# A change to a kernel

A Trainium2 kernel in raw Bass. Each change is traced through the code before it is run; then its result is given, and at the end why.

## The inputs

The reference program's inputs, by name, type and shape:

~~~text
L0_attn_x: float32 [8, 1024, 256]
L0_attn_W_in: float32 [256, 512]
L0_attn_b_in: float32 [512]
L0_attn_conv_w: float32 [256, 1, 4]
L0_attn_conv_b: float32 [256]
L0_attn_W_bc: float32 [256, 32]
L0_attn_b_bc: float32 [32]
L0_attn_W_dt: float32 [256, 256]
L0_attn_b_dt: float32 [256]
L0_attn_A_log: float32 [256, 16]
L0_attn_D: float32 [256]
L0_attn_W_out: float32 [256, 256]
L0_attn_b_out: float32 [256]
L0_attn_ln_g: float32 [256]
L0_attn_ln_b: float32 [256]
L0_ffn_ln_g: float32 [256]
L0_ffn_ln_b: float32 [256]
L0_ffn_aw1: float32 [256, 1024]
L0_ffn_ab1: float32 [1024]
L0_ffn_aw2: float32 [1024, 256]
L0_ffn_ab2: float32 [256]
L0_ffn_gate_w: float32 [256, 6]
L0_ffn_gate_b: float32 [6]
L0_ffn_ew1: float32 [6, 256, 512]
L0_ffn_eb1: float32 [6, 512]
L0_ffn_ew2: float32 [6, 512, 256]
L0_ffn_eb2: float32 [6, 256]
L0_ffn_gens: float32 [4, 256, 256]
L0_ffn_gc_w: float32 [512, 1]
L0_ffn_gc_b: float32 [1]
L0_c: float32 [8, 256]
L0_wmod: float32 [256, 1536]
~~~

## The kernel

This version passes the check below. Parts that the changes do not touch are left out, as marked.

~~~python
import concourse.bass as bass
from concourse import mybir
from contextlib import ExitStack
from math import factorial
f32 = mybir.dt.float32
f16 = mybir.dt.float16
bf16 = mybir.dt.bfloat16
ALU = mybir.AluOpType
ACT = mybir.ActivationFunctionType
AX = mybir.AxisListType.X
def build_adaln_mamba_moe(nc, a, out):
    NB, T, D = a["L0_attn_x"].shape
    NS = a["L0_attn_A_log"].shape[1]
    NE, _, H = a["L0_ffn_ew1"].shape
    HA = a["L0_ffn_aw1"].shape[1]
    P = 128
    KD = D // P
    CH = 512
    NT = CH // P
    CPB = T // CH
    NC = NB * CPB
    TAPS = a["L0_attn_conv_w"].shape[2]
    MA = HA // P
    ME = H // P
    MT = MA + NE * ME
    NOUT = NT + NE * NT
    D1 = D + 1
    RING = 6
    WS = 64.0
    EPS = 1e-5
    SQUARINGS = 4
    TAYLOR = 12
    NROT = a["L0_ffn_gens"].shape[0]
    assert CPB == 2 and KD == 2 and NT == 4 and NS == 16 and ME == 4 and MA == 8
    ctx = ExitStack()
    with ctx:
        def sb(name, shape, dt=f32):
            return ctx.enter_context(nc.sbuf_tensor(name, shape, dt))
        def pb(name, shape=(P, 512), dt=f32):
            return ctx.enter_context(nc.psum_tensor(name, list(shape), dt))
        def sem(name):
            return ctx.enter_context(nc.semaphore(name))
# ... lines 43 to 46 left out
        w1h = sb("w1h", [P, KD, MT * P], f16)
        w1l = sb("w1l", [P, KD, MT * P], f16)
        w2 = sb("w2", [P, MT, D1])
        gate_w = sb("gate_w", [P, KD, NE])
        b1 = sb("b1", [P, MT])
        b_in = sb("b_in", [P, 4])
        b_gh = sb("b_gh", [P, KD])
# ... lines 54 to 56 left out
        b_bc = sb("b_bc", [P, 1])
# ... lines 58 to 64 left out
        ab2_bc = sb("ab2_bc", [P, D1])
        gate_b_bc = sb("gate_b_bc", [P, NE])
        gcb_half = sb("gcb_half", [P, 1])
        eb2r = sb("eb2r", [NE, D1])
        ident = sb("ident", [P, P])
        sel = sb("sel", [P, 2 * NS], bf16)
        before = sb("before", [P, NE, NE])
        after = sb("after", [P, NE, NE])
        neg_half = sb("neg_half", [P, NT])
        eps = sb("eps", [P, NT])
        spare = sb("spare", [P, 1])
        ring = sb("ring", [P, RING, KD, CH])
        u = sb("u", [P, KD, CH])
        xin = sb("xin", [P, NT, D])
        xr = sb("xr", [P, 2, NT, D])
        res = sb("res", [P, NT, D])
# ... lines 81 to 83 left out
        th = sb("th", [P, KD, CH])
        sg = sb("sg", [P, KD, CH])
        bcs = sb("bcs", [P, 2, CH], bf16)
        bcf = sb("bcf", [P, CH])
        dt = sb("dt", [P, KD, CH])
        dtx = sb("dtx", [P, 2, KD, CH])
        xnT = sb("xnT", [P, KD, CH])
        xnh = sb("xnh", [P, KD, CH], f16)
        xnl = sb("xnl", [P, KD, CH], f16)
        rows = sb("rows", [P, 5, D])
        gb_fin = sb("gb_fin", [P, D])
        hid = sb("hid", [P, 2, ME, CH])
        ab = sb("ab", [P, NT, D1])
        na = sb("na", [P, NT, D1])
        y = sb("y", [P, KD, CH])
        state = sb("state", [P, NS, KD])
        st_f = sb("st_f", [P, NT, 6]); mv_f = sb("mv_f", [P, NT, 2]); rs_f = sb("rs_f", [P, NT])
        st_b = sb("st_b", [P, NT, 6]); mv_b = sb("mv_b", [P, NT, 2]); rs_b = sb("rs_b", [P, NT])
        lg = sb("lg", [P, NT, NE]); lgm = sb("lgm", [P, NT, 1]); lgs = sb("lgs", [P, NT, 1])
        rk = sb("rk", [P, NT, NE, NE]); rk2 = sb("rk2", [P, NT, NE, NE]); rsum = sb("rsum", [P, NT, NE])
        wE = sb("wE", [P, NT, NE])
        wT = bcf[0:NE, :]
        zs = sb("zs", [P, NT, 1])
        gt = sb("gt", [P, NT, 1])
        bcp = [pb(f"bcp{i}") for i in range(3)]
        hp = [pb(f"hp{i}") for i in range(2)]
        ep = [pb(f"ep{i}") for i in range(2)]
        misc = pb("misc")
# ... lines 112 to 117 left out
        s_ex_pe = sem("s_ex_pe"); s_ex_v = sem("s_ex_v"); s_ex_a = sem("s_ex_a"); s_v0 = sem("s_v0"); s_ex_q = sem("s_ex_q")
        s_v_pe = sem("s_v_pe"); s_v_ev = sem("s_v_ev")
        s_rt_pe = sem("s_rt_pe"); s_rt_ev = sem("s_rt_ev"); s_r_pe = sem("s_r_pe"); s_r_ev = sem("s_r_ev")
        s_aw = sem("s_aw")
        s_x_in = sem("s_x_in"); s_xr_in = [sem(f"s_xr_in{q}") for q in range(2)]; s_rows_in = sem("s_rows_in"); s_gbf_in = sem("s_gbf_in")
        s_out = sem("s_out")
        s_f_stat = sem("s_f_stat"); s_f_rstd = sem("s_f_rstd"); s_f_hat = sem("s_f_hat"); s_f_t = sem("s_f_t")
# ... lines 125 to 129 left out
        s_hc = sem("s_hc"); s_y = sem("s_y"); s_yinit = sem("s_yinit"); s_y2 = sem("s_y2")
        s_o_pe = sem("s_o_pe"); s_res = sem("s_res"); s_b_stat = sem("s_b_stat"); s_b_rstd = sem("s_b_rstd")
        s_b_hat = sem("s_b_hat"); s_x1 = sem("s_x1"); s_h2 = sem("s_h2"); s_base = sem("s_base")
        s_x_t = sem("s_x_t"); s_xn = sem("s_xn"); s_xnl = sem("s_xnl")
        s_lg_pe = sem("s_lg_pe"); s_rt = sem("s_rt"); s_rexp = sem("s_rexp"); s_w = sem("s_w")
        s_wt_pe = sem("s_wt_pe"); s_wt = sem("s_wt"); s_n_pe = sem("s_n_pe"); s_na = sem("s_na")
        s_hid = sem("s_hid"); s_gelu = sem("s_gelu"); s_eo = sem("s_eo"); s_eo_ev = sem("s_eo_ev")
        s_zs = sem("s_zs"); s_gate = sem("s_gate"); s_wsum = sem("s_wsum"); s_gth4 = sem("s_gth4"); s_mix = sem("s_mix"); s_fin = sem("s_fin")
        rows_dram = nc.dram_tensor("mod_rows", (NB, 5 * D), f32, kind="Internal").ap()
        PLACE = [[n % RING for n in range(NS)], [4, 5, 0, 1, 2, 3, 4, 5, 0, 1, 4, 5, 2, 3, 4, 5]]
        def place_before(q, n):
            return next(m for m in range(n - 1, -NS - 1, -1) if PLACE[q if m >= 0 else 1 - q][m % NS] == PLACE[q][n])
        def on(c):
            return not isinstance(c, int) or 0 <= c < NC
        def wait(eng, s, value):
            if not isinstance(value, int) or value > 0:
                eng.wait_ge(s, value)
# ... lines 147 to 162 left out
        LOOP = True
        LOOP0, LOOP1 = 2, (NC - 2) // 2
        MISC = [("logits", -2, s_rt, 5, 1), ("o0", -1, s_res, 2, 1), ("o1", -1, s_res, 2, 2),
# ... lines 166 to 169 left out
        MISC_AT = {m[0]: i for i, m in enumerate(MISC)}
        def misc_free(eng, use, s):
            for back in range(1, 3 * len(MISC)):
                i = MISC_AT[use] - back
                steps_ago = -(i // len(MISC))
                _, delta, done, per, idx = MISC[i % len(MISC)]
                c = s - steps_ago + delta
                if on(c):
                    eng.wait_ge(done, per * c + idx)
                    return
# ... lines 180 to 182 left out
        def xm(i, slot):
            n = i * 6 + slot
            return (w1f + [hidf])[n // 8][:, n % 8, :].rearrange("p (k c) -> p k c", k=KD)
        eye = xnT[:, 0, :].rearrange("p (k c) -> p k c", k=KD)
        ex_bank = [hp[0], hp[1], ep[0], ep[1]]
        ROUNDS = [("T", 0, 0, 1), ("P", 1, 0, 2), ("P", 2, 1, 3), ("P", 1, 2, 4), ("P", 3, 4, 4), ("P", 3, 4, 4),
                  ("P", 3, 4, 4)]
        V_ROUNDS = (3, 4, 5, 6)
# ... lines 191 to 193 left out
        def round_taken(rd, i):
            by_v = rd in V_ROUNDS
            return (s_ex_v if by_v else s_ex_a), NROT * sum((q in V_ROUNDS) == by_v for q in range(rd)) + i + 1
        def setup_round(s, n):
            if s == -1 and n % 2 == 0:
                return n // 2
            if s == 0 and n % 2 == 0 and 8 + n // 2 < len(ROUNDS):
                return 8 + n // 2
            return None
        assert len(ROUNDS) == 16
        PAIRS = (MT - MA) // 2
# ... lines 205 to 213 left out
        prow2 = sg[0:NB, 0, 0:D]
        sign = sg[0:NB, 1, 0:2 * D].rearrange("p (r c) -> p r c", r=2)
        aw_tmp = res
        g1_bc = na[:, 2, 0:D]
        eb2T = na[:, 3, 0:KD * NE].rearrange("p (k e) -> p k e", k=KD)
        V = [ab[:, 0:KD, :], na[:, 0:KD, :]]
        rT = [hid[:, 1, i, :].rearrange("p (t k c) -> p t k c", t=2, k=KD) for i in range(2)]
        c_tay = [1.0 / factorial(j) for j in range(TAYLOR + 1)]
        SC = 2.0 ** -SQUARINGS
        W1_SLOT0 = 5
        def tok(c_half, b):
            return lambda t: t[b, c_half * CH:(c_half + 1) * CH, :].rearrange("(t p) d -> p t d", p=P)
        block = ctx.enter_context(nc.Block())
        @block.sync
        def _(sp):
            X = a["L0_attn_x"]
            n_mod = [0]
            def ld(s, dst, src):
                sp.dma_start(dst, src).then_inc(s, 16)
            colk = lambda v: v.rearrange("(k p) -> p k", p=P)
            with nc.allow_non_contiguous_dma(reason="small parameters, once"):
# ... lines 235 to 266 left out
                ld(s_ld_ffn, V[0][:, :, D:D1], a["L0_ffn_gc_w"][D:2 * D, :].rearrange("(k p) o -> p k o", p=P))
                for k in range(KD):
                    ld(s_ld_ffn, eb2T[:, k, :], a["L0_ffn_eb2"][:, k * P:(k + 1) * P].rearrange("e p -> p e"))
                ld(s_ld_ffn, w2[:, 0:MA, 0:D], a["L0_ffn_aw2"].rearrange("(m p) d -> p m d", p=P))
                for e in range(NE):
                    ld(s_ld_ffn, w2[:, MA + e * ME:MA + (e + 1) * ME, 0:D],
                       a["L0_ffn_ew2"][e].rearrange("(m p) d -> p m d", p=P))
# ... lines 274 to 280 left out
            def load_piece(j):
                src = a["L0_ffn_aw1"][:, j * H:(j + 1) * H] if j < 2 else a["L0_ffn_ew1"][j - 2]
                sp.dma_start(stage[j % 2], src.rearrange("(k p) n -> p k n", p=P)).then_inc(s_ld_stage[j % 2], 16)
            def step(it, r):
                s = 2 * it + r
                batch = lambda d: it + (r + d) // 2
                par = lambda d: (r + d) % 2
                if on(s - 1):
                    wait(sp, s_fin, 2 * (s - 2))
                    sp.dma_start(xr[:, par(-1), :, :], tok(par(-1), batch(-1))(X)).then_inc(s_xr_in[par(-1)], 16)
                if isinstance(s, int) and s == 1:
                    sp.wait_ge(s_v_ev, 2 * NROT)
                    load_piece(0)
                    load_piece(1)
                if on(s - 3) and r == 0 and on(s - 2):
                    wait(sp, s_fin, 2 * (s - 2))
                    sp.dma_start(gb_fin[:], rows_dram[batch(-2), 4 * D:5 * D].partition_broadcast(P))\
                        .then_inc(s_gbf_in, 16)
                if on(s + 2):
                    wait(sp, s_f_t, 2 * (s + 2))
                    sp.dma_start(xin[:], tok(par(2), batch(2))(X)).then_inc(s_x_in, 16)
                if isinstance(s, int) and s == 1:
                    for j in range(2, MT // ME):
                        sp.wait_ge(s_hi, j - 1)
                        sp.wait_ge(s_lo, j - 1)
                        load_piece(j)
                if r == 0 and on(s - 1) and on(s):
                    wait(sp, s_base, 2 * (s - 1) + 2)
                    sp.dma_start(rows[:], rows_dram[batch(0), :].partition_broadcast(P)
                                 .rearrange("p (r c) -> p r c", r=5)).then_inc(s_rows_in, 16)
            run_steps(sp, step)
        N_LD_MOD = 16 * (1 + KD + 2)
        N_LD_ATTN = 16 * (2 + 8 + 8)
        N_LD_FFN = 16 * (10 + KD + 1 + NE)
        @block.gpsimd
        def _(g):
            G = nc.gpsimd
# ... lines 318 to 335 left out
            def rstd(mv, rs, ready, value, done, per_c):
                g.wait_ge(ready, value)
                G.tensor_tensor(rs[:], mv[:, :, 1], eps[:], ALU.add).then_inc(done, 1)
                g.wait_ge(done, per_c + 1)
                G.tensor_tensor(rs[:], rs[:], neg_half[:], ALU.pow).then_inc(done, 1)
            tmp_rows = xnT[:, :, :].rearrange("p k c -> p (k c)").rearrange("p (t d) -> p t d", t=NT)
            def row(r):
                return rows[:, r:r + 1, :].to_broadcast([P, NT, D])
            g.wait_ge(s_ld_attn, N_LD_ATTN)
            g.wait_ge(s_rows_out, 32)
            def step(it, r):
                s = 2 * it + r
                par = lambda d: (r + d) % 2
                for n in range(NS):
# ... lines 350 to 366 left out
                        else:
                            g.wait_ge(s_y, i)
                        G.tensor_tensor(y[:], y[:], ring[:, PLACE[par(0)][n], :, :], ALU.add).then_inc(s_y, 1)
                    if n == 0 and on(s + 1):
                        rstd(mv_f, rs_f, s_f_stat, 8 * (s + 1) + 8, s_f_rstd, 2 * (s + 1))
                    if n == 2 and on(s - 3):
                        c = s - 3
# ... lines 374 to 380 left out
                    if on(s - 1):
                        c = s - 1
                        X = xr[:, par(-1), :, :]
# ... lines 384 to 421 left out
        def _(pe):
            M = nc.tensor.matmul
            TR = nc.tensor.transpose
# ... lines 425 to 467 left out
            R = V[NROT % 2]
            def fold_round(j):
# ... lines 470 to 473 left out
                    last.then_inc(s_r_pe, 1)
                if j < PAIRS:
                    if j == 1:
                        pe.wait_ge(s_r_ev, 1)
                    if j >= 2:
                        pe.wait_ge(s_rt_ev, j - 1)
                    for t in range(2):
# ... lines 481 to 484 left out
                if j >= 1:
                    jj = j - 1
                    pe.wait_ge(s_rt_ev, jj + 1)
                    for t in range(2):
                        if jj >= 1:
                            pe.wait_ge(s_r_ev, 2 * (jj - 1) + t + 2)
                        for k in range(KD):
                            last = M(ep[t][:, 0:D1], rT[jj % 2][:, t, k, :], R[:, k, :], start=(k == 0), stop=(k == KD - 1))
                        last.then_inc(s_r_pe, 1)
            def setup(s, n):
                rd = setup_round(s, n)
                if rd is not None:
                    exp_round(rd)
                if s == 1 and n < NROT:
                    chain_round(n)
                if s == 1 and n >= NROT - 1:
                    fold_round(n - NROT + 1)
# ... lines 502 to 504 left out
            def spread(c, n, j, q):
                i = 2 * n + j
                prev = i - 3 if i >= 3 else {0: 30, 1: 31, 2: 29}[i] - 2 * NS
                wait(pe, s_hc if prev % 2 else s_dbx, NS * c + prev // 2 + 1)
                M(bcp[i % 3][:], sel[:, j * NS + n:j * NS + n + 1].to_broadcast([P, P]), bcs[:, q, :],
                  start=True, stop=True).then_inc(s_bb, 1)
            def step(it, r):
# ... lines 512 to 589 left out
                def second(o):
                    j0, nk, t = (0, MA, o) if o < NT else (2 + (o - NT) // NT, ME, (o - NT) % NT)
                    wait(pe, s_eo_ev, NOUT * m + o - 1)
                    if o == 0 and isinstance(m, int) and m == 0:
                        pe.wait_ge(s_aw, 6)
                        pe.wait_ge(s_r_ev, MT - MA + 1)
                    pe.wait_ge(s_gelu, MT * m + ME * j0 + nk)
                    for kk in range(nk):
                        last = M(ep[o % 2][:, 0:D1], hid[:, (j0 + kk // ME) % 2, kk % ME, t * P:(t + 1) * P],
                                 w2[:, ME * j0 + kk, :], start=(kk == 0), stop=(kk == nk - 1))
                    last.then_inc(s_eo, 1)
                before_main = {0: ["logits"], 1: ["o0"], 2: ["o1"], 3: ["t0"], 4: ["wt"], 5: ["n0"], 6: ["n3"],
                               7: ["g0"], 8: ["g1"], 10: ["bc"], 12: ["d0"], 14: ["x0"]}
                amid = {3: ["t1"], 4: ["j0"], 5: ["n1"], 6: ["j1"], 12: ["d1"], 14: ["x1"]}
                at_end = {5: ["n2"]}
                def smalls(uses):
                    for use in uses:
                        if on(s + MISC[MISC_AT[use]][1]):
                            small(use)
# ... lines 609 to 640 left out
        def _(act):
            A = nc.scalar.activation
# ... lines 643 to 651 left out
            def setup(s, n):
# ... lines 653 to 660 left out
                if s == 0 and n == 0:
                    act.wait_ge(s_ld_ffn, N_LD_FFN)
                    A(gcb_half[:], gcb_half[:], ACT.Copy, scale=0.5).then_inc(s_par_a, 1)
                if s == 1 and n < NROT:
                    for m in range(KD):
                        act.wait_ge(s_v_pe, 2 * n + m + 1)
                        A(V[(n + 1) % 2][:, m, :], ep[m][:, 0:D1], ACT.Copy).then_inc(s_v_ev, 1)
                if s == 1 and n >= NROT - 1:
                    j = n - NROT + 1
                    if j == 0:
                        act.wait_ge(s_r_pe, 1)
                        A(eb2r[:], hp[1][0:NE, 0:D1], ACT.Copy).then_inc(s_r_ev, 1)
                    if j < PAIRS:
                        act.wait_ge(s_rt_pe, j + 1)
                        if j >= 2:
# ... lines 676 to 678 left out
                    if j >= 1:
                        for t in range(2):
                            kt = 2 * (j - 1) + t
                            act.wait_ge(s_r_pe, kt + 2)
                            A(w2[:, MA + kt, :], ep[t][:, 0:D1], ACT.Copy).then_inc(s_r_ev, 1)
                j = n - W1_SLOT0
                if s == 1 and 0 <= j < MT // ME:
                    act.wait_ge(s_ld_stage[j % 2], 16 * (j // 2 + 1))
                    A(w1h[:, :, j * H:(j + 1) * H], stage[j % 2], ACT.Copy, scale=WS).then_inc(s_hi, 1)
            def exps(c, n, q):
                for k in range(KD):
                    if k == 0:
                        act.wait_ge(s_dt, 2 * c + 2)
                        wait(act, s_y, NS * c + place_before(q, n) + 1)
                    A(ring[:, PLACE[q][n], k, :], dt[:, k, :], ACT.Exp, scale=neg_a[:, k, n:n + 1]).then_inc(s_dA, 1)
            def step(it, r):
# ... lines 695 to 697 left out
                def small(use):
# ... lines 699 to 720 left out
                        A(sg[:, k, :], misc[:], ACT.Identity, bias=b_gh[:, k:k + 1], scale=0.5).then_inc(s_gv, 1)
                    elif use == "wt":
                        act.wait_ge(s_wt_pe, m + 1)
                        wait(act, s_bcs, 4 * (sc + 1) if on(sc) else 0)
                        A(wT[:], misc[0:NE, :], ACT.Copy).then_inc(s_wt, 1)
                    elif use[0] == "n":
                        t = int(use[1])
                        act.wait_ge(s_n_pe, 4 * m + t + 1)
                        wait(act, s_out, 16 * m)
                        A(na[:, t, :], misc[:, 0:D1], ACT.Copy).then_inc(s_na, 1)
                    elif use == "bc":
                        act.wait_ge(s_bc_pe, f + 1)
                        wait(act, s_bcs, 4 * f)
                        A(bcf[:], misc[0:P, :], ACT.Identity, bias=b_bc[:]).then_inc(s_bcf, 1)
                    elif use in ("d0", "d1"):
                        k = int(use[1])
                        act.wait_ge(s_d_pe, 2 * f + k + 1)
# ... lines 738 to 751 left out
                def gelus(j, half):
                    if not on(m):
                        return
                    for mm in (2 * half, 2 * half + 1):
                        h = ME * j + mm
                        act.wait_ge(s_hid, MT * m + h + 1)
                        if h == 0 and isinstance(m, int) and m == 0:
                            act.wait_ge(s_lo, MT // ME)
                            act.wait_ge(s_r_pe, MT - MA + 1)
                        if mm == 0:
                            read = NOUT * m + (-NT * (1 - j) if j < 2 else NT if j < 4 else NT + NT * (j - 3))
                            wait(act, s_eo, read)
                        A(hid[:, j % 2, mm, :], hp[h % 2][:], ACT.Gelu, bias=b1[:, h:h + 1], scale=1.0 / WS)\
                            .then_inc(s_gelu, 1)
                def smalls(uses):
                    for use in uses:
                        if on(s + MISC[MISC_AT[use]][1]):
                            small(use)
# ... lines 770 to 773 left out
                for n in range(NS):
# ... lines 775 to 798 left out
                    smalls(at_end.get(n, []))
                    if n == 8 and on(f):
                        act.wait_ge(s_cv, 9 * f + 8)
                        A(th[:], xc[:], ACT.Tanh).then_inc(s_th, 1)
                    if n == 9 and on(sc):
                        if on(f):
                            act.wait_ge(s_xc, 2 * f + 2)
# ... lines 806 to 815 left out
        def _(v):
            V_ = nc.vector
# ... lines 818 to 851 left out
            def setup(s, n):
# ... lines 853 to 873 left out
                if s == 0 and n == 1:
                    v.wait_ge(s_ld_ffn, N_LD_FFN)
                    for h in range(2):
                        if h:
                            v.wait_ge(s_aw, 2)
                        V_.tensor_tensor(aw_tmp[:], w2[:, 4 * h:4 * h + 4, 0:D], g1_bc.unsqueeze(1).to_broadcast([P, 4, D]),
                                         ALU.mult).then_inc(s_aw, 1)
                        v.wait_ge(s_aw, 2 * h + 1)
                        V_.tensor_reduce(w2[:, 4 * h:4 * h + 4, D:D1], aw_tmp[:], AX, ALU.add).then_inc(s_aw, 1)
                    v.wait_ge(s_aw, 4)
                    V_.tensor_tensor(aw_tmp[:, 0, :], ab2_bc[:, 0:D], g1_bc, ALU.mult).then_inc(s_aw, 1)
                    v.wait_ge(s_aw, 5)
                    V_.tensor_reduce(ab2_bc[:, D:D1], aw_tmp[:, 0, :], AX, ALU.add).then_inc(s_aw, 1)
                    V_.tensor_copy(V[0][:, :, 0:D], eye).then_inc(s_v0, 1)
                j = n - W1_SLOT0
                if s == 1 and 0 <= j < MT // ME:
                    v.wait_ge(s_hi, j + 1)
                    V_.scalar_tensor_tensor(w1l[:, :, j * H:(j + 1) * H], stage[j % 2], WS, w1h[:, :, j * H:(j + 1) * H],
                                            ALU.mult, ALU.subtract).then_inc(s_lo, 1)
            def stats(src, st, mv, done, base):
                for t in range(NT):
                    V_.bn_stats(st[:, t, :], src[:, t, :]).then_inc(done, 1)
                v.wait_ge(done, base + NT)
                V_.memset(spare[:], 0.0)
                for t in range(NT):
                    V_.bn_aggr(mv[:, t, :], st[:, t, :]).then_inc(done, 1)
            def normalise(dst, src, mv, rs, done):
                for t in range(NT):
                    V_.tensor_scalar(dst[:, t, :], src[:, t, :], mv[:, t, 0:1], rs[:, t:t + 1], ALU.subtract, ALU.mult)\
                        .then_inc(done, 1)
            def step(it, r):
# ... lines 905 to 907 left out
                def take(oo):
                    if not on(m):
                        return
                    v.wait_ge(s_eo, NOUT * m + oo + 1)
                    bank = ep[oo % 2][:, 0:D1]
                    if oo < NT:
                        if oo == 0:
                            wait(v, s_mix, 5 * m)
                            if isinstance(m, int) and m == 0:
                                v.wait_ge(s_r_pe, MT - MA + 1)
                        V_.tensor_tensor(ab[:, oo, :], bank, ab2_bc[:], ALU.add).then_inc(s_eo_ev, 1)
                    else:
                        e, t = (oo - NT) // NT, (oo - NT) % NT
                        if e == 0:
                            v.wait_ge(s_na, 4 * m + t + 1)
                        else:
                            v.wait_ge(s_eo_ev, NOUT * m + oo - NT + 1)
                        V_.scalar_tensor_tensor(na[:, t, :], bank, wE[:, t, e:e + 1], na[:, t, :], ALU.mult, ALU.add)\
                            .then_inc(s_eo_ev, 1)
                for n in range(NS):
                    grp, i = n // 4, n % 4
                    outs = [] if i < 2 else [None, 2 * (i - 2), None, 2 * (i - 2) + 1] if grp == 0 else \
                        [NT + NT * (2 * grp + i - 4) + t for t in range(NT)]
                    def take_at(pos):
                        if outs and outs[pos] is not None:
                            take(outs[pos])
                    if n == 0 and on(o):
                        v.wait_ge(s_eo_ev, NOUT * o + NOUT)
                        V_.tensor_tensor(zs[:], ab[:, :, D:D1], na[:, :, D:D1], ALU.add).then_inc(s_zs, 1)
                        V_.tensor_tensor(na[:, :, 0:D], na[:, :, 0:D], ab[:, :, 0:D], ALU.subtract).then_inc(s_mix, 1)
                    if on(sc):
                        base = 2 * NS * sc + 2 * n
                        bi, ci = 2 * NS * sc + 2 * n + 1, 2 * NS * sc + 2 * n + 2
                        v.wait_ge(s_bb, bi)
                        if n == 0:
                            v.wait_ge(s_dtx, 2 * sc + 2)
                        wait(v, s_scan, base)
                        V_.tensor_tensor(u[:], dtx[:, par(0), :, :], bcp[(2 * n) % 3][:].unsqueeze(1).to_broadcast([P, KD, CH]),
                                         ALU.mult).then_inc(s_dbx, 1)
                    take_at(0)
                    if on(sc):
                        slot_ = ring[:, PLACE[par(0)][n], :, :]
                        for k in range(KD):
                            v.wait_ge(s_dA, base + k + 1)
                            v.wait_ge(s_dbx, NS * sc + n + 1)
                            V_.tensor_tensor_scan(slot_[:, k, :], slot_[:, k, :], u[:, k, :],
                                                  0.0 if par(0) == 0 else state[:, n, k:k + 1], ALU.mult, ALU.add)\
                                .then_inc(s_scan, 1)
                            take_at(1 + k)
                        if par(0) == 0:
                            v.wait_ge(s_scan, base + 2)
                            V_.tensor_copy(state[:, n, :], slot_[:, :, CH - 1]).then_inc(s_tail, 1)
# ... lines 960 to 963 left out
                        V_.tensor_tensor(slot_, slot_, bcp[(2 * n + 1) % 3][:].unsqueeze(1).to_broadcast([P, KD, CH]),
                                         ALU.mult).then_inc(s_hc, 1)
                    else:
                        take_at(1)
                        take_at(2)
                    take_at(3)
                    if n == 0:
                        if on(f):
                            v.wait_ge(s_x_in, 16 * (f + 1))
                            stats(xin, st_f, mv_f, s_f_stat, 8 * f)
                        if on(m):
                            v.wait_ge(s_lg_pe, m + 1)
                            V_.tensor_tensor(lg[:], misc[:, 0:8 * NT].rearrange("p (t e) -> p t e", t=NT)[:, :, 0:NE],
                                             gate_b_bc[:].unsqueeze(1).to_broadcast([P, NT, NE]), ALU.add)\
                                .then_inc(s_rt, 1)
                            v.wait_ge(s_rt, 5 * m + 1)
                            other = lg[:].unsqueeze(2).to_broadcast([P, NT, NE, NE])
                            mine = lg[:].unsqueeze(3).to_broadcast([P, NT, NE, NE])
                            V_.tensor_tensor(rk[:], other, mine, ALU.is_ge)
                            V_.tensor_tensor(rk2[:], other, mine, ALU.is_gt)
# ... lines 984 to 1015 left out
                    if n == 3 and on(m):
# ... lines 1017 to 1021 left out
                        v.wait_ge(s_wsum, m + 1)
                        V_.reciprocal(lgs[:], lgs[:]).then_inc(s_w, 1)
                        v.wait_ge(s_w, 3 * m + 2)
                        V_.tensor_tensor(wE[:], wE[:], lgs[:].to_broadcast([P, NT, NE]), ALU.mult).then_inc(s_w, 1)
                    if n == 4 and on(b):
                        v.wait_ge(s_b_rstd, 6 * b + 2)
                        normalise(res, res, mv_b, rs_b, s_b_hat)
# ... lines 1029 to 1068 left out
                    if n == 11:
# ... lines 1070 to 1072 left out
                        if on(f):
                            v.wait_ge(s_bcf, f + 1)
                            q = par(1)
                            V_.tensor_copy(bcs[:, q, :], bcf[:]).then_inc(s_bcs, 1)
                            v.wait_ge(s_bcs, 4 * f + 1)
                            V_.tensor_tensor(bcf[P // 2:P, :], bcf[P // 2:P, :], bcs[P // 2:P, q, :], ALU.subtract)\
                                .then_inc(s_bcs, 1)
# ... lines 1080 to 1096 left out
def kernel(**inputs):
# ... lines 1098 to 1103 left out
    for name, value in inputs.items():
        arr = _np.ascontiguousarray(value)
        arrays[f"in_{name}_dram"] = arr
        args[name] = nc.dram_tensor(f"in_{name}_dram", arr.shape, _mybir.dt.from_np(arr.dtype), kind="ExternalInput").ap()
    shape = inputs["L0_attn_x"].shape
    out = nc.dram_tensor("out_0_dram", shape, _mybir.dt.float32, kind="ExternalOutput").ap()
# ... lines 1110 to 1113 left out
~~~

## The check

Each version is built for the chip and then run in the instruction-level simulator with its race detector on. The run must end, and the outputs must be finite and agree with the reference within bounds. A version can fail by a data race, a semaphore race, a deadlock, NaN or inf, wrong values, a read of memory that it has not written, or a refusal by the build. The simulator fills memory that was never written with NaN and refuses most reads of bytes that still belong to an earlier tile. The race detector takes semaphore waits and drains, with what follows from them, as order. Queue order serves between TensorE's matmuls and transposes, except in the row-tile case below; on another engine it does not order a compute instruction's write after an earlier compute instruction's read, whatever the distance. It also counts as data races, when nothing orders them, two engines on one PSUM bank and 32-partition quadrant, reads included; two matmuls from different row tiles of one tiling mode into one bank and quadrant; and two Pool instructions in which different Q7 cores both read or both write the same 16 partitions, the cores being counted from each operand's start partition. A wait on an engine's compute instruction covers its earlier compute instructions. Most reads of SBUF or PSUM bytes last written under another tensor's name are refused, padding included.

## Change 1, to the kernel above

~~~diff
--- before.py
+++ after.py
@@ -26,6 +26,7 @@
     NOUT = NT + NE * NT
     D1 = D + 1
     RING = 6
+    FULL = 3
     WS = 64.0
     EPS = 1e-5
     SQUARINGS = 4
@@ -47,6 +48,8 @@
         w1h = sb("w1h", [P, KD, MT * P], f16)
         w1l = sb("w1l", [P, KD, MT * P], f16)
         w2 = sb("w2", [P, MT, D1])
+        w2_16 = w2[:, :, :].bitcast(f16)
+        w2h, w2l = w2_16[:, :, 0:D1], w2_16[:, :, D1:2 * D1]
         gate_w = sb("gate_w", [P, KD, NE])
         b1 = sb("b1", [P, MT])
         b_in = sb("b_in", [P, 4])
@@ -73,8 +76,9 @@
         neg_half = sb("neg_half", [P, NT])
         eps = sb("eps", [P, NT])
         spare = sb("spare", [P, 1])
+        spare8 = sb("spare8", [P, MA, 1])
         ring = sb("ring", [P, RING, KD, CH])
-        u = sb("u", [P, KD, CH])
+        u = sb("u", [P, CH])
         xin = sb("xin", [P, NT, D])
         xr = sb("xr", [P, 2, NT, D])
         res = sb("res", [P, NT, D])
@@ -84,7 +88,7 @@
         th = sb("th", [P, KD, CH])
         sg = sb("sg", [P, KD, CH])
         bcs = sb("bcs", [P, 2, CH], bf16)
-        bcf = sb("bcf", [P, CH])
+        bcf = xin[:, 0:2, :].rearrange("p t d -> p (t d)")
         dt = sb("dt", [P, KD, CH])
         dtx = sb("dtx", [P, 2, KD, CH])
         xnT = sb("xnT", [P, KD, CH])
@@ -93,6 +97,9 @@
         rows = sb("rows", [P, 5, D])
         gb_fin = sb("gb_fin", [P, D])
         hid = sb("hid", [P, 2, ME, CH])
+        hidh = hid[:, 0, :, :].bitcast(f16).rearrange("p m (l c) -> p (m l) c", l=2).rearrange("p (j m) c -> p j m c", j=2)
+        hidl = hid[:, 1, :, :].bitcast(f16).rearrange("p m (l c) -> p (m l) c", l=2).rearrange("p (j m) c -> p j m c", j=2)
+        full = sb("full", [P, FULL, CH])
         ab = sb("ab", [P, NT, D1])
         na = sb("na", [P, NT, D1])
         y = sb("y", [P, KD, CH])
@@ -100,9 +107,10 @@
         st_f = sb("st_f", [P, NT, 6]); mv_f = sb("mv_f", [P, NT, 2]); rs_f = sb("rs_f", [P, NT])
         st_b = sb("st_b", [P, NT, 6]); mv_b = sb("mv_b", [P, NT, 2]); rs_b = sb("rs_b", [P, NT])
         lg = sb("lg", [P, NT, NE]); lgm = sb("lgm", [P, NT, 1]); lgs = sb("lgs", [P, NT, 1])
-        rk = sb("rk", [P, NT, NE, NE]); rk2 = sb("rk2", [P, NT, NE, NE]); rsum = sb("rsum", [P, NT, NE])
+        rk, rk2 = [th[:, k, 0:NT * NE * NE].rearrange("p (t i j) -> p t i j", t=NT, i=NE) for k in range(KD)]
+        rsum = sb("rsum", [P, NT, NE])
         wE = sb("wE", [P, NT, NE])
-        wT = bcf[0:NE, :]
+        wT = xin[0:NE, 2:4, :].rearrange("p t d -> p (t d)")
         zs = sb("zs", [P, NT, 1])
         gt = sb("gt", [P, NT, 1])
         bcp = [pb(f"bcp{i}") for i in range(3)]
@@ -118,6 +126,7 @@
         s_ex_pe = sem("s_ex_pe"); s_ex_v = sem("s_ex_v"); s_ex_a = sem("s_ex_a"); s_v0 = sem("s_v0"); s_ex_q = sem("s_ex_q")
         s_v_pe = sem("s_v_pe"); s_v_ev = sem("s_v_ev")
         s_rt_pe = sem("s_rt_pe"); s_rt_ev = sem("s_rt_ev"); s_r_pe = sem("s_r_pe"); s_r_ev = sem("s_r_ev")
+        s_r_hi = sem("s_r_hi"); s_eb2 = sem("s_eb2"); s_aw_hi = sem("s_aw_hi")
         s_aw = sem("s_aw")
         s_x_in = sem("s_x_in"); s_xr_in = [sem(f"s_xr_in{q}") for q in range(2)]; s_rows_in = sem("s_rows_in"); s_gbf_in = sem("s_gbf_in")
         s_out = sem("s_out")
@@ -133,7 +142,7 @@
         s_x_t = sem("s_x_t"); s_xn = sem("s_xn"); s_xnl = sem("s_xnl")
         s_lg_pe = sem("s_lg_pe"); s_rt = sem("s_rt"); s_rexp = sem("s_rexp"); s_w = sem("s_w")
         s_wt_pe = sem("s_wt_pe"); s_wt = sem("s_wt"); s_n_pe = sem("s_n_pe"); s_na = sem("s_na")
-        s_hid = sem("s_hid"); s_gelu = sem("s_gelu"); s_eo = sem("s_eo"); s_eo_ev = sem("s_eo_ev")
+        s_hid = sem("s_hid"); s_gelu = sem("s_gelu"); s_hlo_v = sem("s_hlo_v"); s_hlo_p = sem("s_hlo_p"); s_eo = sem("s_eo"); s_eo_ev = sem("s_eo_ev")
         s_zs = sem("s_zs"); s_gate = sem("s_gate"); s_wsum = sem("s_wsum"); s_gth4 = sem("s_gth4"); s_mix = sem("s_mix"); s_fin = sem("s_fin")
         rows_dram = nc.dram_tensor("mod_rows", (NB, 5 * D), f32, kind="Internal").ap()
         PLACE = [[n % RING for n in range(NS)], [4, 5, 0, 1, 2, 3, 4, 5, 0, 1, 4, 5, 2, 3, 4, 5]]
@@ -214,6 +223,8 @@
         prow2 = sg[0:NB, 0, 0:D]
         sign = sg[0:NB, 1, 0:2 * D].rearrange("p (r c) -> p r c", r=2)
         aw_tmp = res
+        aw = xr[:, :, :, :].rearrange("p a t d -> p (a t) d")
+        aw_col = spare8
         g1_bc = na[:, 2, 0:D]
         eb2T = na[:, 3, 0:KD * NE].rearrange("p (k e) -> p k e", k=KD)
         V = [ab[:, 0:KD, :], na[:, 0:KD, :]]
@@ -267,7 +278,7 @@
                 ld(s_ld_ffn, V[0][:, :, D:D1], a["L0_ffn_gc_w"][D:2 * D, :].rearrange("(k p) o -> p k o", p=P))
                 for k in range(KD):
                     ld(s_ld_ffn, eb2T[:, k, :], a["L0_ffn_eb2"][:, k * P:(k + 1) * P].rearrange("e p -> p e"))
-                ld(s_ld_ffn, w2[:, 0:MA, 0:D], a["L0_ffn_aw2"].rearrange("(m p) d -> p m d", p=P))
+                ld(s_ld_ffn, aw, a["L0_ffn_aw2"].rearrange("(m p) d -> p m d", p=P))
                 for e in range(NE):
                     ld(s_ld_ffn, w2[:, MA + e * ME:MA + (e + 1) * ME, 0:D],
                        a["L0_ffn_ew2"][e].rearrange("(m p) d -> p m d", p=P))
@@ -287,6 +298,8 @@
                 par = lambda d: (r + d) % 2
                 if on(s - 1):
                     wait(sp, s_fin, 2 * (s - 2))
+                    if isinstance(s, int) and s == 1:
+                        sp.wait_ge(s_aw, 8)
                     sp.dma_start(xr[:, par(-1), :, :], tok(par(-1), batch(-1))(X)).then_inc(s_xr_in[par(-1)], 16)
                 if isinstance(s, int) and s == 1:
                     sp.wait_ge(s_v_ev, 2 * NROT)
@@ -296,14 +309,14 @@
                     wait(sp, s_fin, 2 * (s - 2))
                     sp.dma_start(gb_fin[:], rows_dram[batch(-2), 4 * D:5 * D].partition_broadcast(P))\
                         .then_inc(s_gbf_in, 16)
-                if on(s + 2):
-                    wait(sp, s_f_t, 2 * (s + 2))
-                    sp.dma_start(xin[:], tok(par(2), batch(2))(X)).then_inc(s_x_in, 16)
                 if isinstance(s, int) and s == 1:
                     for j in range(2, MT // ME):
                         sp.wait_ge(s_hi, j - 1)
                         sp.wait_ge(s_lo, j - 1)
                         load_piece(j)
+                if on(s + 2):
+                    wait(sp, s_bcs, 4 * (s + 2))
+                    sp.dma_start(xin[:], tok(par(2), batch(2))(X)).then_inc(s_x_in, 16)
                 if r == 0 and on(s - 1) and on(s):
                     wait(sp, s_base, 2 * (s - 1) + 2)
                     sp.dma_start(rows[:], rows_dram[batch(0), :].partition_broadcast(P)
@@ -341,6 +354,10 @@
             tmp_rows = xnT[:, :, :].rearrange("p k c -> p (k c)").rearrange("p (t d) -> p t d", t=NT)
             def row(r):
                 return rows[:, r:r + 1, :].to_broadcast([P, NT, D])
+            def hidden_low(m, h):
+                g.wait_ge(s_gelu, MT * m + h + 1)
+                G.tensor_tensor(hidl[:, h // ME % 2, h % ME, :], full[:, h % FULL, :], hidh[:, h // ME % 2, h % ME, :],
+                                ALU.subtract).then_inc(s_hlo_p, 1)
             g.wait_ge(s_ld_attn, N_LD_ATTN)
             g.wait_ge(s_rows_out, 32)
             def step(it, r):
@@ -367,6 +384,9 @@
                         else:
                             g.wait_ge(s_y, i)
                         G.tensor_tensor(y[:], y[:], ring[:, PLACE[par(0)][n], :, :], ALU.add).then_inc(s_y, 1)
+                    if on(s - 2) and n % 4 < 2:
+                        hidden_low(s - 2, ME * (2 * (n // 4) + n % 4) + 1)
+                        hidden_low(s - 2, ME * (2 * (n // 4) + n % 4) + 3)
                     if n == 0 and on(s + 1):
                         rstd(mv_f, rs_f, s_f_stat, 8 * (s + 1) + 8, s_f_rstd, 2 * (s + 1))
                     if n == 2 and on(s - 3):
@@ -474,7 +494,7 @@
                     last.then_inc(s_r_pe, 1)
                 if j < PAIRS:
                     if j == 1:
-                        pe.wait_ge(s_r_ev, 1)
+                        pe.wait_ge(s_eb2, 1)
                     if j >= 2:
                         pe.wait_ge(s_rt_ev, j - 1)
                     for t in range(2):
@@ -487,7 +507,7 @@
                     pe.wait_ge(s_rt_ev, jj + 1)
                     for t in range(2):
                         if jj >= 1:
-                            pe.wait_ge(s_r_ev, 2 * (jj - 1) + t + 2)
+                            pe.wait_ge(s_r_ev, 2 * (jj - 1) + t + 1)
                         for k in range(KD):
                             last = M(ep[t][:, 0:D1], rT[jj % 2][:, t, k, :], R[:, k, :], start=(k == 0), stop=(k == KD - 1))
                         last.then_inc(s_r_pe, 1)
@@ -505,7 +525,10 @@
             def spread(c, n, j, q):
                 i = 2 * n + j
                 prev = i - 3 if i >= 3 else {0: 30, 1: 31, 2: 29}[i] - 2 * NS
-                wait(pe, s_hc if prev % 2 else s_dbx, NS * c + prev // 2 + 1)
+                if prev % 2:
+                    wait(pe, s_hc, NS * c + prev // 2 + 1)
+                else:
+                    wait(pe, s_dbx, 2 * NS * c + 2 * (prev // 2) + 2)
                 M(bcp[i % 3][:], sel[:, j * NS + n:j * NS + n + 1].to_broadcast([P, P]), bcs[:, q, :],
                   start=True, stop=True).then_inc(s_bb, 1)
             def step(it, r):
@@ -591,12 +614,15 @@
                     j0, nk, t = (0, MA, o) if o < NT else (2 + (o - NT) // NT, ME, (o - NT) % NT)
                     wait(pe, s_eo_ev, NOUT * m + o - 1)
                     if o == 0 and isinstance(m, int) and m == 0:
-                        pe.wait_ge(s_aw, 6)
-                        pe.wait_ge(s_r_ev, MT - MA + 1)
-                    pe.wait_ge(s_gelu, MT * m + ME * j0 + nk)
+                        pe.wait_ge(s_aw, 8)
+                        pe.wait_ge(s_r_ev, MT - MA)
+                    pe.wait_ge(s_hlo_v, MT // 2 * m + (ME * j0 + nk) // 2)
+                    pe.wait_ge(s_hlo_p, MT // 2 * m + (ME * j0 + nk) // 2)
                     for kk in range(nk):
-                        last = M(ep[o % 2][:, 0:D1], hid[:, (j0 + kk // ME) % 2, kk % ME, t * P:(t + 1) * P],
-                                 w2[:, ME * j0 + kk, :], start=(kk == 0), stop=(kk == nk - 1))
+                        hs = lambda w: w[:, (j0 + kk // ME) % 2, kk % ME, t * P:(t + 1) * P]
+                        for n, (hpart, wpart) in enumerate(((hidh, w2h), (hidh, w2l), (hidl, w2h))):
+                            last = M(ep[o % 2][:, 0:D1], hs(hpart), wpart[:, ME * j0 + kk, :],
+                                     start=(kk == 0 and n == 0), stop=(kk == nk - 1 and n == 2))
                     last.then_inc(s_eo, 1)
                 before_main = {0: ["logits"], 1: ["o0"], 2: ["o1"], 3: ["t0"], 4: ["wt"], 5: ["n0"], 6: ["n3"],
                                7: ["g0"], 8: ["g1"], 10: ["bc"], 12: ["d0"], 14: ["x0"]}
@@ -661,6 +687,10 @@
                 if s == 0 and n == 0:
                     act.wait_ge(s_ld_ffn, N_LD_FFN)
                     A(gcb_half[:], gcb_half[:], ACT.Copy, scale=0.5).then_inc(s_par_a, 1)
+                if s == 0 and n == 1:
+                    act.wait_ge(s_aw, 6)
+                    A(w2h[:, 0:MA, 0:D], aw, ACT.Copy, scale=WS).then_inc(s_aw_hi, 1)
+                    A(w2h[:, 0:MA, D:D1], aw_col[:], ACT.Copy, scale=WS).then_inc(s_aw_hi, 1)
                 if s == 1 and n < NROT:
                     for m in range(KD):
                         act.wait_ge(s_v_pe, 2 * n + m + 1)
@@ -669,7 +699,7 @@
                     j = n - NROT + 1
                     if j == 0:
                         act.wait_ge(s_r_pe, 1)
-                        A(eb2r[:], hp[1][0:NE, 0:D1], ACT.Copy).then_inc(s_r_ev, 1)
+                        A(eb2r[:], hp[1][0:NE, 0:D1], ACT.Copy, scale=WS).then_inc(s_eb2, 1)
                     if j < PAIRS:
                         act.wait_ge(s_rt_pe, j + 1)
                         if j >= 2:
@@ -680,7 +710,7 @@
                         for t in range(2):
                             kt = 2 * (j - 1) + t
                             act.wait_ge(s_r_pe, kt + 2)
-                            A(w2[:, MA + kt, :], ep[t][:, 0:D1], ACT.Copy).then_inc(s_r_ev, 1)
+                            A(w2h[:, MA + kt, :], ep[t][:, 0:D1], ACT.Copy, scale=WS).then_inc(s_r_hi, 1)
                 j = n - W1_SLOT0
                 if s == 1 and 0 <= j < MT // ME:
                     act.wait_ge(s_ld_stage[j % 2], 16 * (j // 2 + 1))
@@ -721,8 +751,8 @@
                         A(sg[:, k, :], misc[:], ACT.Identity, bias=b_gh[:, k:k + 1], scale=0.5).then_inc(s_gv, 1)
                     elif use == "wt":
                         act.wait_ge(s_wt_pe, m + 1)
-                        wait(act, s_bcs, 4 * (sc + 1) if on(sc) else 0)
-                        A(wT[:], misc[0:NE, :], ACT.Copy).then_inc(s_wt, 1)
+                        wait(act, s_f_t, 2 * (f + 1) if on(f) else 2 * NC)
+                        A(wT, misc[0:NE, :], ACT.Copy).then_inc(s_wt, 1)
                     elif use[0] == "n":
                         t = int(use[1])
                         act.wait_ge(s_n_pe, 4 * m + t + 1)
@@ -730,8 +760,8 @@
                         A(na[:, t, :], misc[:, 0:D1], ACT.Copy).then_inc(s_na, 1)
                     elif use == "bc":
                         act.wait_ge(s_bc_pe, f + 1)
-                        wait(act, s_bcs, 4 * f)
-                        A(bcf[:], misc[0:P, :], ACT.Identity, bias=b_bc[:]).then_inc(s_bcf, 1)
+                        act.wait_ge(s_f_t, 2 * f + 2)
+                        A(bcf, misc[0:P, :], ACT.Identity, bias=b_bc[:]).then_inc(s_bcf, 1)
                     elif use in ("d0", "d1"):
                         k = int(use[1])
                         act.wait_ge(s_d_pe, 2 * f + k + 1)
@@ -758,10 +788,12 @@
                         if h == 0 and isinstance(m, int) and m == 0:
                             act.wait_ge(s_lo, MT // ME)
                             act.wait_ge(s_r_pe, MT - MA + 1)
+                        wait(act, s_hlo_p if h % 2 == 0 else s_hlo_v, MT // 2 * m + (h - FULL) // 2 + 1)
                         if mm == 0:
                             read = NOUT * m + (-NT * (1 - j) if j < 2 else NT if j < 4 else NT + NT * (j - 3))
                             wait(act, s_eo, read)
-                        A(hid[:, j % 2, mm, :], hp[h % 2][:], ACT.Gelu, bias=b1[:, h:h + 1], scale=1.0 / WS)\
+                        A(full[:, h % FULL, :], hp[h % 2][:], ACT.Gelu, bias=b1[:, h:h + 1], scale=1.0 / WS)
+                        A(hidh[:, j % 2, mm, :], hp[h % 2][:], ACT.Gelu, bias=b1[:, h:h + 1], scale=1.0 / WS)\
                             .then_inc(s_gelu, 1)
                 def smalls(uses):
                     for use in uses:
@@ -799,6 +831,8 @@
                     smalls(at_end.get(n, []))
                     if n == 8 and on(f):
                         act.wait_ge(s_cv, 9 * f + 8)
+                        if on(m):
+                            act.wait_ge(s_rt, 5 * m + 5)
                         A(th[:], xc[:], ACT.Tanh).then_inc(s_th, 1)
                     if n == 9 and on(sc):
                         if on(f):
@@ -876,15 +910,25 @@
                     for h in range(2):
                         if h:
                             v.wait_ge(s_aw, 2)
-                        V_.tensor_tensor(aw_tmp[:], w2[:, 4 * h:4 * h + 4, 0:D], g1_bc.unsqueeze(1).to_broadcast([P, 4, D]),
+                        V_.tensor_tensor(aw_tmp[:], aw[:, 4 * h:4 * h + 4, :], g1_bc.unsqueeze(1).to_broadcast([P, 4, D]),
                                          ALU.mult).then_inc(s_aw, 1)
                         v.wait_ge(s_aw, 2 * h + 1)
-                        V_.tensor_reduce(w2[:, 4 * h:4 * h + 4, D:D1], aw_tmp[:], AX, ALU.add).then_inc(s_aw, 1)
+                        V_.tensor_reduce(aw_col[:, 4 * h:4 * h + 4, :], aw_tmp[:], AX, ALU.add).then_inc(s_aw, 1)
                     v.wait_ge(s_aw, 4)
                     V_.tensor_tensor(aw_tmp[:, 0, :], ab2_bc[:, 0:D], g1_bc, ALU.mult).then_inc(s_aw, 1)
                     v.wait_ge(s_aw, 5)
                     V_.tensor_reduce(ab2_bc[:, D:D1], aw_tmp[:, 0, :], AX, ALU.add).then_inc(s_aw, 1)
                     V_.tensor_copy(V[0][:, :, 0:D], eye).then_inc(s_v0, 1)
+                    v.wait_ge(s_aw_hi, 2)
+                    V_.scalar_tensor_tensor(w2l[:, 0:MA, 0:D], aw, WS, w2h[:, 0:MA, 0:D], ALU.mult, ALU.subtract)\
+                        .then_inc(s_aw, 1)
+                    V_.scalar_tensor_tensor(w2l[:, 0:MA, D:D1], aw_col[:], WS, w2h[:, 0:MA, D:D1], ALU.mult, ALU.subtract)\
+                        .then_inc(s_aw, 1)
+                if s == 1 and n >= NROT:
+                    for kt in range(2 * (n - NROT), min(2 * (n - NROT) + 2, MT - MA)):
+                        v.wait_ge(s_r_hi, kt + 1)
+                        V_.scalar_tensor_tensor(w2l[:, MA + kt, :], ep[kt % 2][:, 0:D1], WS, w2h[:, MA + kt, :],
+                                                ALU.mult, ALU.subtract).then_inc(s_r_ev, 1)
                 j = n - W1_SLOT0
                 if s == 1 and 0 <= j < MT // ME:
                     v.wait_ge(s_hi, j + 1)
@@ -915,7 +959,7 @@
                             wait(v, s_mix, 5 * m)
                             if isinstance(m, int) and m == 0:
                                 v.wait_ge(s_r_pe, MT - MA + 1)
-                        V_.tensor_tensor(ab[:, oo, :], bank, ab2_bc[:], ALU.add).then_inc(s_eo_ev, 1)
+                        V_.scalar_tensor_tensor(ab[:, oo, :], bank, 1.0 / WS, ab2_bc[:], ALU.mult, ALU.add).then_inc(s_eo_ev, 1)
                     else:
                         e, t = (oo - NT) // NT, (oo - NT) % NT
                         if e == 0:
@@ -924,6 +968,10 @@
                             v.wait_ge(s_eo_ev, NOUT * m + oo - NT + 1)
                         V_.scalar_tensor_tensor(na[:, t, :], bank, wE[:, t, e:e + 1], na[:, t, :], ALU.mult, ALU.add)\
                             .then_inc(s_eo_ev, 1)
+                def hidden_low(h):
+                    v.wait_ge(s_gelu, MT * m + h + 1)
+                    V_.tensor_tensor(hidl[:, h // ME % 2, h % ME, :], full[:, h % FULL, :], hidh[:, h // ME % 2, h % ME, :],
+                                     ALU.subtract).then_inc(s_hlo_v, 1)
                 for n in range(NS):
                     grp, i = n // 4, n % 4
                     outs = [] if i < 2 else [None, 2 * (i - 2), None, 2 * (i - 2) + 1] if grp == 0 else \
@@ -931,6 +979,8 @@
                     def take_at(pos):
                         if outs and outs[pos] is not None:
                             take(outs[pos])
+                        if i < 2 and on(m) and pos in (1, 3):
+                            hidden_low(ME * (2 * grp + i) + pos - 1)
                     if n == 0 and on(o):
                         v.wait_ge(s_eo_ev, NOUT * o + NOUT)
                         V_.tensor_tensor(zs[:], ab[:, :, D:D1], na[:, :, D:D1], ALU.add).then_inc(s_zs, 1)
@@ -941,19 +991,17 @@
                         v.wait_ge(s_bb, bi)
                         if n == 0:
                             v.wait_ge(s_dtx, 2 * sc + 2)
-                        wait(v, s_scan, base)
-                        V_.tensor_tensor(u[:], dtx[:, par(0), :, :], bcp[(2 * n) % 3][:].unsqueeze(1).to_broadcast([P, KD, CH]),
-                                         ALU.mult).then_inc(s_dbx, 1)
-                    take_at(0)
-                    if on(sc):
                         slot_ = ring[:, PLACE[par(0)][n], :, :]
                         for k in range(KD):
+                            wait(v, s_scan, base + k)
+                            V_.tensor_tensor(u[:], dtx[:, par(0), k, :], bcp[(2 * n) % 3][:], ALU.mult).then_inc(s_dbx, 1)
+                            take_at(2 * k)
                             v.wait_ge(s_dA, base + k + 1)
-                            v.wait_ge(s_dbx, NS * sc + n + 1)
-                            V_.tensor_tensor_scan(slot_[:, k, :], slot_[:, k, :], u[:, k, :],
+                            v.wait_ge(s_dbx, base + k + 1)
+                            V_.tensor_tensor_scan(slot_[:, k, :], slot_[:, k, :], u[:],
                                                   0.0 if par(0) == 0 else state[:, n, k:k + 1], ALU.mult, ALU.add)\
                                 .then_inc(s_scan, 1)
-                            take_at(1 + k)
+                            take_at(2 * k + 1)
                         if par(0) == 0:
                             v.wait_ge(s_scan, base + 2)
                             V_.tensor_copy(state[:, n, :], slot_[:, :, CH - 1]).then_inc(s_tail, 1)
@@ -964,9 +1012,8 @@
                         V_.tensor_tensor(slot_, slot_, bcp[(2 * n + 1) % 3][:].unsqueeze(1).to_broadcast([P, KD, CH]),
                                          ALU.mult).then_inc(s_hc, 1)
                     else:
-                        take_at(1)
-                        take_at(2)
-                    take_at(3)
+                        for pos in range(4):
+                            take_at(pos)
                     if n == 0:
                         if on(f):
                             v.wait_ge(s_x_in, 16 * (f + 1))
@@ -977,6 +1024,8 @@
                                              gate_b_bc[:].unsqueeze(1).to_broadcast([P, NT, NE]), ALU.add)\
                                 .then_inc(s_rt, 1)
                             v.wait_ge(s_rt, 5 * m + 1)
+                            if on(sc):
+                                v.wait_ge(s_dt, 2 * sc + 2)
                             other = lg[:].unsqueeze(2).to_broadcast([P, NT, NE, NE])
                             mine = lg[:].unsqueeze(3).to_broadcast([P, NT, NE, NE])
                             V_.tensor_tensor(rk[:], other, mine, ALU.is_ge)
@@ -1022,7 +1071,8 @@
                         v.wait_ge(s_wsum, m + 1)
                         V_.reciprocal(lgs[:], lgs[:]).then_inc(s_w, 1)
                         v.wait_ge(s_w, 3 * m + 2)
-                        V_.tensor_tensor(wE[:], wE[:], lgs[:].to_broadcast([P, NT, NE]), ALU.mult).then_inc(s_w, 1)
+                        V_.scalar_tensor_tensor(wE[:], wE[:], 1.0 / WS, lgs[:].to_broadcast([P, NT, NE]), ALU.mult, ALU.mult)\
+                            .then_inc(s_w, 1)
                     if n == 4 and on(b):
                         v.wait_ge(s_b_rstd, 6 * b + 2)
                         normalise(res, res, mv_b, rs_b, s_b_hat)
@@ -1073,7 +1123,7 @@
                         if on(f):
                             v.wait_ge(s_bcf, f + 1)
                             q = par(1)
-                            V_.tensor_copy(bcs[:, q, :], bcf[:]).then_inc(s_bcs, 1)
+                            V_.tensor_copy(bcs[:, q, :], bcf).then_inc(s_bcs, 1)
                             v.wait_ge(s_bcs, 4 * f + 1)
                             V_.tensor_tensor(bcf[P // 2:P, :], bcf[P // 2:P, :], bcs[P // 2:P, q, :], ALU.subtract)\
                                 .then_inc(s_bcs, 1)
~~~

### Trace

1. Hunks in diff order.
- `FULL = 3`. `w2h`, `w2l` are f16 views of `w2`. `spare8` is new and `u` shrinks to `[P, CH]`.
- `bcf` moves onto `xin[:, 0:2]` and `wT` onto `xin[0:NE, 2:4]`.
- `hidh`, `hidl` are f16 views of `hid[:, 0]` and `hid[:, 1]`. `full` is new. `rk`, `rk2` move into `th`.
- New semaphores: `s_r_hi`, `s_eb2`, `s_aw_hi`, `s_hlo_v`, `s_hlo_p`.
- `aw` is a view of `xr`, `aw_col` is `spare8`, and the aw2 load goes to `aw`.
- Sync: the first `xr` load waits `s_aw` 8; the `xin` load waits `s_bcs` and comes later in the step.
- Pool: `hidden_low` for odd h.
- PE: fold waits, `spread` counts, and `second` with three f16 products.
- ACT: `w2h` writes, `eb2r` scaled, waits of `wt` and `bc`, double Gelu, and a `th` wait.
- Vector: `w2l` writes, even-h `hidden_low`, `u` per k, `s_dt` wait before `rk`, and `1/WS` factors.

2. Constants. The last group gives `NT + NT * (2*3 + 3 - 4) + 3 = 27`, so NOUT is 28 and NE is 6. MT is 32 and PAIRS is 12. Fold rounds ending at n=15 put NROT at 4.

3. Is the f16 view of `w2` sound? A row is 257 fp32 words, or 514 halves. `w2h` takes bytes 0..513 and `w2l` bytes 514..1027. A 2-byte start is legal under the Trainium skill's SBUF operand-start-alignment rule. The halves share no byte, and both lie within one tensor name.

4. Adapter half. Vector raises `s_aw` to 6 and ACT then writes `w2h[:, 0:MA]` with two increments of `s_aw_hi`. Vector waits for 2, then writes `w2l` and brings `s_aw` to 8. Sync waits 8 before it overwrites `xr` at s=1. At s=2 the other half follows the same Sync wait. The load count is unchanged, one for one. ACT and Vector both stop at s=0, n=1, and ACT needs only the first six increments, which Vector issues before its own wait.

5. Fold. At n=4, ACT (j=1) reads `ep[0]` for kt=0 and raises `s_r_hi` to 1. Vector then reads `ep[0]`, writes `w2l` and raises `s_r_ev` to 1. PE at jj=1, t=0 waits `2*0 + 0 + 1 = 1`, and t=1 waits 2. At jj=11, t=1 it waits 22. Vector covers kt 22 and 23 at n=15, total 24 = MT-MA, which `second` awaits. Two readers of one bank are separated by `s_r_hi`. `eb2r` has moved to `s_eb2`, and PE waits for it at j=1, long before the routing products of m=0.

6. Could `u` be overwritten under a scan? At k=0 the wait is `s_scan >= base`, and at k=1 `base + 1`, the previous scan. The scan waits `s_dbx >= base + k + 1`. In `spread`, i=3 has prev=0 and waits `32c + 2`, both multiplies of state 0. For i=0, prev is -2 and the wait is `32c - 2 + 2 = 32c`, all of the chunk before. The doubled count is consistent on the printed lines.

7. `full` slots. h=3 waits `s_hlo_v` 1 (h=0), h=4 waits `s_hlo_p` 1 (h=1), h=5 waits `s_hlo_v` 2 (h=2). For h=0 of m the value is `16m - 1`, Pool's 15th, which is h=29. For h=1 it is `16m`, Vector's h=30; for h=2 it is `16m`, Pool's h=31. Each names the last reader of that slot. The first Gelu has no increment, but the second follows it on ACT and a wait on it covers the first.

8. Hidden halves. `hid[:, 0]` as f16 is `[P, 4, 1024]`, regrouped to `[P, 2, 4, 512]`, with contiguous steps. PE waits 4 and 4 for the eight adapter rows, and `(4*j0 + 4)/2` for an expert; at j0=7 that is 16. Reuse of `hidh[0]` at j=0 waits `s_eo` 28m-4, when outputs 20..23 (j0=6) are done. `hidl` is written only after that Gelu. The rT copies lie in `hid[:, 1]`, and the h=0 Gelu waits `s_r_pe` 25 before them.

9. Does the small `full` ring close a cycle? Gelu 4 needs Pool's low part of h=1, placed after Pool's add for n=0. That add needs Vector's `s_hc` of n=0, behind Vector's low parts 0 and 2, which need Gelu 2. Of the low parts, Gelu 2 needs only the previous chunk's h=31. Gelu 7 needs Vector's low part 4, which is behind the scan of n=1 and hence the exponentials of n=1. Where ACT places `exps` against `gelus`, and PE its `spread` and `second` calls, is left out. Vector's second multiply for n now also follows its takes at positions 0 and 1. No cycle is shown, but this remains the weak point.

10. `xin` as `bcf`. ACT writes `bcf` after `s_f_t >= 2f + 2`, when the transposes have consumed xin. The load for chunk s+2 waits `s_bcs 4(s+2)`, all four increments of chunk s+1. The removed `s_bcs` wait in `bc` is implied: chunk f's own load waited 4f, and `s_f_t` descends from that load.

11. `wT` on xin. It is written at n=4 after `s_f_t` of chunk f, whose transposes are at n=3. Its PE readers n0..n3 end at n=6, before `bc` at n=10. The next load follows `s_bcs`, hence `s_bcf`, hence `s_bc_pe`, hence those reads. With f off, no later load exists and the wait is 2*NC, the full total.

12. Sync delays in step 1: the loads of pieces 2..7 need `s_hi` up to 6, reached by n=10, and the xin load follows. Its consumer is n=0 of the next step. The rows load follows too and serves the next batch.

13. `rk` and `rk2` take 4*36 = 144 words of each 512-word row. Vector waits `s_dt 2sc + 2` first. ACT waits `s_rt 5m + 5` before Tanh at n=8. With f off, does the n=9 work on `th` race? ACT's `wt` at n=4 waited `s_wt_pe`, which depends on `wE` and so on the ranking already finished. With sc off, older Vector reads of `th` precede Vector's waits on its own scans or on `s_rt`; any reader on another engine is in omitted lines.

14. Scaling. Products carry 64; `ab` multiplies by 1/64 and `wE` holds w/64. `eb2r` holds 64 times its value, against `wT` = w/64. The dropped low-times-low term is near 2^-22. Values agree.

15. Space: +6144 - 2048 - 2048 - 1152 + 32 = +928 bytes per partition. The total cannot be formed. The f16 operands are SBUF on Pool, and PSUM is read only by ACT and Vector.

16. Weighing: no certain fault was met. The riskiest new access is the write of `full[:, h % FULL]`, closed by the parity wait `MT // 2 * m + (h - FULL) // 2 + 1`. The remaining doubt is a cycle through omitted queue order, or an omitted reader of `th`. The forecast is a pass.

Verdict before the run: it passes the check (chance of passing: 72 in 100).

### Result

The version passed the check.

## Why change 1 passed

A near version deadlocked:

~~~text
DeadlockException: Deadlock detected!
simulate(): machine quiescent with 19 timeline(s) still parked — deadlock:
  Core 0: ACT waits for SP, SP waits for DVE, DVE waits for ACT.
  The program has branches, so an instruction said to be still to come may never run.
  Core 0: ACT is stuck at I-9821 (Activation, kernel.py:717): s_ld_stage0 (Sem103) is 16 and must be >= 32. SP I-118 (DMACopy, kernel.py:294) would add 16, but comes 2 instructions after I-115, where SP is stuck; 2 more instructions would add to it.
  Core 0: SP is stuck at I-115 (DMACopy, kernel.py:314): s_bcs (Sem149) is 8 an
~~~

From that version to this one:

~~~diff
--- before.py
+++ after.py
@@ -310,7 +310,4 @@
                     sp.dma_start(gb_fin[:], rows_dram[batch(-2), 4 * D:5 * D].partition_broadcast(P))\
                         .then_inc(s_gbf_in, 16)
-                if on(s + 2):
-                    wait(sp, s_bcs, 4 * (s + 2))
-                    sp.dma_start(xin[:], tok(par(2), batch(2))(X)).then_inc(s_x_in, 16)
                 if isinstance(s, int) and s == 1:
                     for j in range(2, MT // ME):
@@ -318,4 +315,7 @@
                         sp.wait_ge(s_lo, j - 1)
                         load_piece(j)
+                if on(s + 2):
+                    wait(sp, s_bcs, 4 * (s + 2))
+                    sp.dma_start(xin[:], tok(par(2), batch(2))(X)).then_inc(s_x_in, 16)
                 if r == 0 and on(s - 1) and on(s):
                     wait(sp, s_base, 2 * (s - 1) + 2)
~~~

The easiest place to break was the order of loads on Sync at s = 1. `bcf` now lies in `xin`, so the next `xin` load must `wait(sp, s_bcs, 4 * (s + 2))`, which is 12. Only 8 exists when the step begins; the last four come from Vector at n = 11, after ACT's `bc` at n = 10.

Sync must also feed ACT's weight pieces in that step. Piece j is used at n = j + 5, so piece 2 is needed at n = 7, where ACT waits for `s_ld_stage[0]` = 32.

The near version put the `s_bcs` wait before the piece loop. Its message shows ACT with `s_ld_stage0` at 16 against 32, Sync at I-115 with `s_bcs` at 8, and the needed I-118 behind it. The printed threshold is cut off; the code gives 12. Vector likely sat at `v.wait_ge(s_hi, j + 1)` for j = 2.

This version runs the loop first. Piece 7 needs `s_hi` and `s_lo` at 6, produced around n = 10 without the new `xin` data. `xin` is first read at n = 0 of the next step. The rule comes from the code and the message: Sync does not go past an unmet wait, so no load behind it is issued.

On a chip. No chip run of this version is shown, and a pass in the simulator leaves that open.

The trace in hindsight. The forecast was right. Step 12 decided it: the pieces need `s_hi` only up to 6, and the `xin` load follows. It did not state that the opposite order closes a cycle at n = 7.

Step 7 is false in "Each names the last reader of that slot". For h = 0, 1, 2 of a later chunk the last readers of slots 0, 1, 2 are h = 30, 31, 29, while the waits name h = 29, 30, 31. Step 16 repeats it in "closed by the parity wait". The h = 2 wait still covers h = 29, an earlier Pool instruction. For h = 0 and 1 the likely cover is `s_hid` after PE's low-half waits reached 16m in `second`, but PE's call order is left out.

Step 12 also counts the rows load among the loads of step 1. Its guard `r == 0` keeps it out of s = 1; it is first issued here at s = 2.

Steps 9 and 13 rested on left-out lines; the result settles their doubts for the simulator.

To carry over. When a buffer is reused and its reload gains a later wait, check what the same queue must still issue behind that wait in the same step, and whether the awaited increments depend on it. For a ring whose length does not divide the count per chunk, recompute the first trips after the wrap.
